# Full Perceiver decoder layer in raw Bass: chunk-skipping cross-attention, clamped self-attention and an expert-choice FFN with one-hot dispatch and combine

A Trainium2 kernel in raw Bass, reviewed for correctness before it was run.

## The reference

~~~python
import numpy as np
import jax
import jax.numpy as jnp
def _softmax(x, axis=-1):
    return jax.nn.softmax(x, axis=axis)
def _gelu(x):
    return jax.nn.gelu(x, approximate=True)
def _silu(x):
    return jax.nn.silu(x)
def _sigmoid(x):
    return jax.nn.sigmoid(x)
def _layernorm(x, axis=-1, eps=1e-05):
    m = jnp.mean(x, axis=axis, keepdims=True)
    v = jnp.var(x, axis=axis, keepdims=True)
    return (x - m) / jnp.sqrt(v + eps)
def _scatter_add(tgt, idx, src, axis=0):
    return tgt.at[idx].add(src)
def _segment_sum(src, seg, n):
    return jax.ops.segment_sum(src, seg, n)
kernel_name = 'mk_perceiver_d1_seqx_r2_97bf9a'
def setup_inputs(seed: int=0):
    np.random.seed(seed)
    _w = jnp.asarray
    def _rec_inputs():
        import jax
        import jax.numpy as jnp
        _rk = jax.random.key(seed)
        x = -0.0002928 + 1 * jax.random.normal(jax.random.fold_in(_rk, 1), (4, 128, 512), jnp.float32)
        _lenS = 128 - jax.random.randint(jax.random.fold_in(_rk, 7), (4,), 0, max(1, 128 // 4) + 1, jnp.int32)
        _lenS2 = 2048 - jax.random.randint(jax.random.fold_in(_rk, 8), (4,), 0, max(1, 2048 // 4) + 1, jnp.int32)
        _ctx_1024P = jax.random.normal(jax.random.fold_in(_rk, 11), (4, 16, 512), jnp.float32)
        _ctx_1024c = jax.random.dirichlet(jax.random.fold_in(_rk, 511), 0.3 * jnp.ones((16,), jnp.float32), (4, 2048))
        _ctx_1024t = jnp.einsum('bsk,bkd->bsd', _ctx_1024c, _ctx_1024P)
        _ctx_1024t = _ctx_1024t * jax.lax.rsqrt(jnp.mean(jnp.square(_ctx_1024t)) + 1e-12) * 0.953939
        ctx_1024 = -1.39393e-06 + 0.999914 * (_ctx_1024t + 0.3 * jax.random.normal(jax.random.fold_in(_rk, 611), (4, 2048, 512), jnp.float32))
        fside_BxS2_0 = 0.0132156 + 1.00766 * jax.random.normal(jax.random.fold_in(_rk, 12), (4, 2048), jnp.float32)
        _validS = jnp.arange(128)[None, :] < _lenS[:, None]
        _validS2 = jnp.arange(2048)[None, :] < _lenS2[:, None]
        _causal = jnp.tril(jnp.ones((128, 128), dtype=bool))
        mask_BxS2_bk0 = jnp.logical_not(jnp.broadcast_to(_validS2[:, :], (4, 2048)))
        return (x, ctx_1024, fside_BxS2_0, mask_BxS2_bk0)
    x, ctx_1024, fside_BxS2_0, mask_BxS2_bk0 = _rec_inputs()
    def _L0_xattn_setup():
        import jax, jax.numpy as jnp
        import numpy as np
        EMBED_DIM = 512
        NUM_HEADS = 16
        HEAD_DIM = EMBED_DIM // NUM_HEADS
        B, SQ, SK = (2, 1024, 1024)
        key = jax.random.key(seed)
        ks = jax.random.split(key, 10)
        s = 1.0 / np.sqrt(EMBED_DIM)
        return {'tgt': jax.random.normal(ks[0], (B, SQ, EMBED_DIM), jnp.float32), 'mem': jax.random.normal(ks[1], (B, SK, EMBED_DIM), jnp.float32), 'attn_bias': jax.random.normal(ks[2], (B, SK), jnp.float32), 'memory_key_padding_mask': jax.random.randint(ks[3], (B, SK), 0, 2).astype(bool), 'Wq_w': jax.random.normal(ks[4], (EMBED_DIM, EMBED_DIM), jnp.float32) * s, 'Wq_b': jnp.zeros((EMBED_DIM,), jnp.float32), 'Wkv_w': jax.random.normal(ks[5], (2 * EMBED_DIM, EMBED_DIM), jnp.float32) * s, 'Wkv_b': jnp.zeros((2 * EMBED_DIM,), jnp.float32), 'out_w': jax.random.normal(ks[6], (EMBED_DIM, EMBED_DIM), jnp.float32) * s, 'out_b': jnp.zeros((EMBED_DIM,), jnp.float32)}
    _L0_xattn_all = _L0_xattn_setup()
    _L0_xattn_in = {k: v for k, v in _L0_xattn_all.items() if k in ('Wq_w', 'Wq_b', 'Wkv_w', 'Wkv_b', 'out_w', 'out_b')}
    del _L0_xattn_all
    def _L0_attn_setup():
        import jax, jax.numpy as jnp
        import numpy as np
        B, T, D, H = (2, 1024, 512, 16)
        DH = D // H
        EPS = 1e-07
        HI = 1.0 - 1e-07
        def _clamp(x):
            return jnp.clip(x, EPS, HI)
        def _clamp_nan(x):
            return jnp.nan_to_num(jnp.clip(x, EPS, HI), nan=0.0)
        key = jax.random.key(seed)
        ks = jax.random.split(key, 9)
        s = 0.02
        return {'hidden_states': jax.random.normal(ks[0], (B, T, D), jnp.float32), 'Wq': jax.random.normal(ks[1], (D, D), jnp.float32) * s, 'bq': jax.random.normal(ks[2], (D,), jnp.float32) * s, 'Wk': jax.random.normal(ks[3], (D, D), jnp.float32) * s, 'bk': jax.random.normal(ks[4], (D,), jnp.float32) * s, 'Wv': jax.random.normal(ks[5], (D, D), jnp.float32) * s, 'bv': jax.random.normal(ks[6], (D,), jnp.float32) * s, 'Wo': jax.random.normal(ks[7], (D, D), jnp.float32) * s, 'bo': jax.random.normal(ks[8], (D,), jnp.float32) * s}
    _L0_attn_all = _L0_attn_setup()
    _L0_attn_in = {k: v for k, v in _L0_attn_all.items() if k in ('Wq', 'bq', 'Wk', 'bk', 'Wv', 'bv', 'Wo', 'bo')}
    del _L0_attn_all
    def _L0_ffn_setup():
        import jax, jax.numpy as jnp
        import numpy as np
        N, T, D = (4, 2048, 512)
        NUM_EXPERTS = 8
        EXPERT_CAP = 2.0
        MLP_RATIO = 4
        HIDDEN = MLP_RATIO * D
        key = jax.random.key(seed)
        k1, k2, k3, k4 = jax.random.split(key, 4)
        x = jax.random.normal(k1, (N, T, D), dtype=jnp.float32)
        gate_w = jax.random.truncated_normal(k2, -2.0, 2.0, (D, NUM_EXPERTS), dtype=jnp.float32) * 0.02
        w1 = jax.random.normal(k3, (NUM_EXPERTS, D, HIDDEN), dtype=jnp.float32) * 0.02
        w2 = jax.random.normal(k4, (NUM_EXPERTS, HIDDEN, D), dtype=jnp.float32) * 0.02
        return {'x': x, 'gate_w': gate_w, 'w1': w1, 'w2': w2}
    _L0_ffn_all = _L0_ffn_setup()
    _L0_ffn_in = {k: v for k, v in _L0_ffn_all.items() if k in ('gate_w', 'w1', 'w2')}
    del _L0_ffn_all
    return {'x': x, 'ctx_1024': ctx_1024, 'fside_BxS2_0': fside_BxS2_0, 'mask_BxS2_bk0': mask_BxS2_bk0, 'L0_xattn_Wq_w': _L0_xattn_in['Wq_w'], 'L0_xattn_Wq_b': _L0_xattn_in['Wq_b'], 'L0_xattn_Wkv_w': _L0_xattn_in['Wkv_w'], 'L0_xattn_Wkv_b': _L0_xattn_in['Wkv_b'], 'L0_xattn_out_w': _L0_xattn_in['out_w'], 'L0_xattn_out_b': _L0_xattn_in['out_b'], 'L0_attn_Wq': _L0_attn_in['Wq'], 'L0_attn_bq': _L0_attn_in['bq'], 'L0_attn_Wk': _L0_attn_in['Wk'], 'L0_attn_bk': _L0_attn_in['bk'], 'L0_attn_Wv': _L0_attn_in['Wv'], 'L0_attn_bv': _L0_attn_in['bv'], 'L0_attn_Wo': _L0_attn_in['Wo'], 'L0_attn_bo': _L0_attn_in['bo'], 'L0_ffn_gate_w': _L0_ffn_in['gate_w'], 'L0_ffn_w1': _L0_ffn_in['w1'], 'L0_ffn_w2': _L0_ffn_in['w2']}
def reference(x, ctx_1024, fside_BxS2_0, mask_BxS2_bk0, L0_xattn_Wq_w, L0_xattn_Wq_b, L0_xattn_Wkv_w, L0_xattn_Wkv_b, L0_xattn_out_w, L0_xattn_out_b, L0_attn_Wq, L0_attn_bq, L0_attn_Wk, L0_attn_bk, L0_attn_Wv, L0_attn_bv, L0_attn_Wo, L0_attn_bo, L0_ffn_gate_w, L0_ffn_w1, L0_ffn_w2):
    import jax
    import jax.numpy as jnp
    def _L0_xattn_ref(tgt, mem, attn_bias, memory_key_padding_mask, Wq_w, Wq_b, Wkv_w, Wkv_b, out_w, out_b):
        import jax, jax.numpy as jnp
        import numpy as np
        EMBED_DIM = 512
        NUM_HEADS = 16
        HEAD_DIM = EMBED_DIM // NUM_HEADS
        B, SQ, SK = (2, 1024, 1024)
        b, sq, _ = tgt.shape
        sk = mem.shape[1]
        q = (tgt @ Wq_w.T + Wq_b).reshape(b, sq, NUM_HEADS, HEAD_DIM)
        kv = (mem @ Wkv_w.T + Wkv_b).reshape(b, sk, 2, NUM_HEADS, HEAD_DIM)
        k, v = (kv[:, :, 0], kv[:, :, 1])
        scale = 1.0 / np.sqrt(HEAD_DIM)
        scores = jnp.einsum('bthd,bshd->bhts', q, k * scale)
        scores = scores + attn_bias[:, None, None, :]
        pad = jnp.where(memory_key_padding_mask, 0.0, -jnp.inf).astype(scores.dtype)
        scores = scores + pad[:, None, None, :]
        attn = jax.nn.softmax(scores, axis=-1)
        ctx = jnp.einsum('bhts,bshd->bthd', attn, v)
        out = ctx.reshape(b, sq, EMBED_DIM) @ out_w.T + out_b
        return out
    def _L0_attn_ref(hidden_states, Wq, bq, Wk, bk, Wv, bv, Wo, bo):
        import jax, jax.numpy as jnp
        import numpy as np
        B, T, D, H = (2, 1024, 512, 16)
        DH = D // H
        EPS = 1e-07
        HI = 1.0 - 1e-07
        def _clamp(x):
            return jnp.clip(x, EPS, HI)
        def _clamp_nan(x):
            return jnp.nan_to_num(jnp.clip(x, EPS, HI), nan=0.0)
        b, t, d = hidden_states.shape
        scaling = DH ** (-0.5)
        def heads(x):
            return x.reshape(b, t, H, DH).transpose(0, 2, 1, 3)
        q = _clamp_nan(heads((hidden_states @ Wq.T + bq) * scaling))
        k = _clamp_nan(heads(hidden_states @ Wk.T + bk))
        v = _clamp_nan(heads(hidden_states @ Wv.T + bv))
        attn_weights = _clamp(jnp.einsum('bhtd,bhsd->bhts', q, k))
        attn_probs = _clamp(jax.nn.softmax(attn_weights, axis=-1))
        attn_out = _clamp(jnp.einsum('bhts,bhsd->bhtd', attn_probs, v))
        attn_out = attn_out.transpose(0, 2, 1, 3).reshape(b, t, d)
        return _clamp_nan(attn_out @ Wo.T + bo)
    def _L0_ffn_ref(x, gate_w, w1, w2):
        import jax, jax.numpy as jnp
        import numpy as np
        N, T, D = (4, 2048, 512)
        NUM_EXPERTS = 8
        EXPERT_CAP = 2.0
        MLP_RATIO = 4
        HIDDEN = MLP_RATIO * D
        x = x.astype(jnp.float32)
        n, t, d = x.shape
        k = int(EXPERT_CAP * t / NUM_EXPERTS)
        scores = jnp.einsum('ntd,de->nte', x, gate_w)
        probs = jax.nn.softmax(scores, axis=-1)
        probs = jnp.transpose(probs, (0, 2, 1))
        g, m = jax.lax.top_k(probs, k)
        xin = jax.vmap(lambda xb, mb: xb[mb])(x, m)
        h = jax.nn.gelu(jnp.einsum('nekd,edf->nekf', xin, w1))
        h = jnp.einsum('nekf,efd->nekd', h, w2)
        weighted = g[..., None] * h
        flat_idx = (m + jnp.arange(n, dtype=m.dtype)[:, None, None] * t).reshape(-1)
        out = jnp.zeros((n * t, d), dtype=jnp.float32).at[flat_idx].add(weighted.reshape(-1, d))
        out = out.reshape(n, t, d)
        return out.astype(jnp.bfloat16)
    x = x + _L0_xattn_ref(_layernorm(x, axis=-1), ctx_1024, fside_BxS2_0, mask_BxS2_bk0, L0_xattn_Wq_w, L0_xattn_Wq_b, L0_xattn_Wkv_w, L0_xattn_Wkv_b, L0_xattn_out_w, L0_xattn_out_b)
    x = x + _L0_attn_ref(_layernorm(x, axis=-1), L0_attn_Wq, L0_attn_bq, L0_attn_Wk, L0_attn_bk, L0_attn_Wv, L0_attn_bv, L0_attn_Wo, L0_attn_bo)
    x = x + _L0_ffn_ref(_layernorm(x, axis=-1), L0_ffn_gate_w, L0_ffn_w1, L0_ffn_w2)
    return x
_drawn_inputs = setup_inputs
def setup_inputs(seed=0):
    import zlib
    import numpy as np
    out = dict(_drawn_inputs(seed))
    spreads = {'L0_xattn_Wq_b': (0.0, 0.392), 'L0_xattn_Wkv_b': (0.0, 0.1), 'L0_xattn_out_b': (0.0, 0.1)}
    factors = {'L0_attn_Wq': 8.0,
     'L0_attn_bq': 8.0,
     'L0_attn_Wk': 8.0,
     'L0_attn_bk': 8.0,
     'L0_attn_bv': 8.0,
     'L0_attn_bo': 5.032}
    for name, (base, spread) in spreads.items():
        noise = np.random.default_rng([zlib.crc32(name.encode()), seed]).standard_normal(out[name].shape)
        drawn = base * np.exp(spread * noise) if base else spread * noise
        out[name] = jnp.asarray(drawn.astype(out[name].dtype))
    for name, factor in factors.items():
        out[name] = (out[name] * factor).astype(out[name].dtype)
    return out
~~~

## The kernel

A first version; none has passed the check yet.

The kernel runs the whole layer on one core with hand-placed semaphores. On chip it builds a table of the context chunks that hold an attended key, plus each batch's last chunk, then loops over only those chunks with an online softmax. Clamped self-attention follows, with all sixteen heads in row-tiled matmuls. The expert FFN picks 32 tokens per expert with `max`/`match_replace`, gathers and scatters them through one-hot matmuls, and streams the expert weights through two buffer pairs, one of which reuses the attention weights' space.

~~~python
from contextlib import ExitStack
import concourse.bass as bass
from concourse import mybir
ALU = mybir.AluOpType
ACT = mybir.ActivationFunctionType
AX = mybir.AxisListType
F32 = mybir.dt.float32
BF16 = mybir.dt.bfloat16
I32 = mybir.dt.int32
U8 = mybir.dt.uint8
P = 128
B, T, D = 4, 128, 512
SK = 2048
H, DH = 16, 32
KC = D // P
NCH = SK // P
NJ = B * NCH
STRIPS = P // DH
E, F = 8, 2048
CAP = 2 * T // E
FC = F // P
HV = DH + 1
MASKED = 1.0e30
EPS_LN = 1e-5
LO, HI = 1e-7, 1.0 - 1e-7
SCALE = DH ** -0.5
def decoder_layer(nc, x, ctx_t, key_bias, key_mask, wq, bq, wk, bk, wv, bv, wo, bo,
                  sq, sbq, sk, sbk, sv, sbv, so, sbo, gate, w1, w2, out):
    with ExitStack() as ctx:
        def sb(name, shape, dt=F32):
            return ctx.enter_context(nc.sbuf_tensor(name, shape, dt))
        def sem(name):
            return ctx.enter_context(nc.semaphore(name))
        att_w = sb("att_w", [P, 8, KC, D])
        wq_s, wk_s, wv_s, wo_s, sq_s, sk_s, sv_s, so_s = (att_w[:, i] for i in range(8))
        ffn_a = sb("ffn_a", [P, 2, KC * F])
        flat = att_w[:].rearrange("p a k n -> p (a k n)").rearrange("p (i n) -> p i n", i=2)
        w1_s = [ffn_a[:, 0, :].rearrange("p (k f) -> p k f", k=KC), flat[:, 0, :].rearrange("p (k f) -> p k f", k=KC)]
        w2_s = [ffn_a[:, 1, :].rearrange("p (c n) -> p c n", c=FC), flat[:, 1, :].rearrange("p (c n) -> p c n", c=FC)]
        x_s = sb("x_s", [P, B, D])
        norm = sb("norm", [P, B, D])
        tr = sb("tr", [P, KC, B * T])
        qk = sb("qk", [P, 2, B, KC, T])
        qt, kt2 = qk[:, 0], qk[:, 1]
        big_a = sb("big_a", [P, H, P])
        big_b = sb("big_b", [P, H, P])
        state = sb("state", [P, B, H, HV])
        run_max = sb("run_max", [P, B, H])
        ctx_s = sb("ctx_s", [P, KC, P])
        kt_s = sb("kt_s", [P, KC, P])
        q_now = sb("q_now", [P, KC, T])
        v_s = sb("v_s", [P, B, H, HV])
        bv_b = sb("bv_b", [P, D])
        bo_b = sb("bo_b", [P, D])
        sbv_b = sb("sbv_b", [P, D])
        sbo_b = sb("sbo_b", [P, D])
        cols = sb("cols", [P, 4, KC])
        gate_s = sb("gate_s", [P, KC, E])
        ident = sb("ident", [P, P])
        bias3 = sb("bias3", [P, P], BF16)
        ones3 = sb("ones3", [P, P], BF16)
        mc = sb("mc", [P, H])
        mnew = sb("mnew", [P, H])
        negm = sb("negm", [P, H])
        mdiff = sb("mdiff", [P, H])
        alpha = sb("alpha", [P, H])
        norm_c = sb("norm_c", [P, B, H])
        stats = sb("stats", [P, B, 6])
        aggr = sb("aggr", [P, B, 2])
        rstd = sb("rstd", [P, B])
        minus_half = sb("minus_half", [P, B])
        mask_s = sb("mask_s", [NJ, P], U8)
        kb_s = sb("kb_s", [NJ, P])
        kb_m = sb("kb_m", [NJ, P])
        kb_3 = sb("kb_3", [NJ, 3, P], BF16)
        idx = sb("idx", [NJ, 8])
        tri = sb("tri", [NJ, NJ])
        slots = sb("slots", [NJ, NJ + 1])
        pick = sb("pick", [NJ, NJ + 1])
        table = sb("table", [1, 2 * (NJ + 1) + 1], I32)
        gsm = sb("gsm", [P, 4, B * E])
        gred = sb("gred", [P, 4, B])
        prob_t = ctx_s[0:B * E, 0]
        work = ctx_s[0:B * E, 1:3]
        top8 = sb("top8", [B * E, 8])
        chosen = kt_s[0:B * E, 0:3]
        slot_t = sb("slot_t", [P, B * E])
        iota_s = sb("iota_s", [P, CAP])
        onehot = big_b[:].rearrange("p h k -> p (h k)")[:, 0:B * E * CAP].rearrange("p (b e s) -> p b e s", b=B, e=E)
        weighted = big_a[:].rearrange("p h k -> p (h k)")[:, 0:B * E * CAP].rearrange("p (e b s) -> p e b s", b=B, e=E)
        xin = qk[:].rearrange("p i b k t -> p (i b k t)").rearrange("p (k e n) -> p k e n", k=KC, e=E)
        spare = state[:].rearrange("p b h d -> p (b h d)")
        back = spare[:, 0:E * T].rearrange("p (e t) -> p e t", e=E)
        y_s = spare[:, E * T:E * T + 2 * D].rearrange("p (i n) -> p i n", i=2)
        back_now = sb("back_now", [P, 2, T])
        h_s = tr[:].rearrange("p k n -> p (k n)").rearrange("p (c n) -> p c n", c=FC)
        rounded = big_b[:].rearrange("p h k -> p (h k)").bitcast(BF16)[:, 0:B * D].rearrange("p (b n) -> p b n", b=B)
        ps = ctx.enter_context(nc.psum_tensor("ps", [P, 4, 512], F32))
        pk = ctx.enter_context(nc.psum_tensor("pk", [P, 512], F32))
        pv = ctx.enter_context(nc.psum_tensor("pv", [P, 512], F32))
        po = ctx.enter_context(nc.psum_tensor("po", [P, 2, 512], F32))
        banks = [ps[:, 0], ps[:, 1], ps[:, 2], ps[:, 3], pk[:], pv[:], po[:, 0], po[:, 1]]
        rows3 = nc.dram_tensor("rows3", [NJ, 3, P], BF16, kind="Internal").ap()
        in_mask, in_x, in_kv, in_q, in_o, in_s, in_gate, in_cols = (sem(f"in_{n}") for n in (
            "mask", "x", "kv", "q", "o", "s", "gate", "cols"))
        rows_out = sem("rows_out")
        consts = sem("consts")
        act_ok = sem("act_ok"); place_mm = sem("place_mm"); place_ok = sem("place_ok")
        pick_ok = sem("pick_ok"); table_mm = sem("table_mm"); table_ok = sem("table_ok"); rows_ok = sem("rows_ok")
        ctx_in = sem("ctx_in"); bias_in = sem("bias_in"); k_mm = sem("k_mm"); v_mm = sem("v_mm")
        k_out = sem("k_out"); v_out = sem("v_out"); s_mm = sem("s_mm"); q_staged = sem("q_staged")
        negm_ok = sem("negm_ok"); alpha_ok = sem("alpha_ok"); p_ok = sem("p_ok"); pt_mm = sem("pt_mm")
        pt_dve = sem("pt_dve"); pt_act = sem("pt_act"); pv_mm = sem("pv_mm"); summed = sem("summed")
        loop_dve = sem("loop_dve")
        var_ok = sem("var_ok"); rstd_ok = sem("rstd_ok")
        dchain = sem("dchain"); pchain = sem("pchain")
        normed = [sem(f"normed{i}") for i in range(5)]
        tr_mm = [sem(f"tr_mm{i}") for i in range(5)]
        tr_dve = [sem(f"tr_dve{i}") for i in range(5)]
        tr_act = [sem(f"tr_act{i}") for i in range(5)]
        q_mm = sem("q_mm"); q_out = sem("q_out")
        o_mm = sem("o_mm"); o_out = sem("o_out")
        q2_mm = sem("q2_mm"); k2_mm = sem("k2_mm"); v2_mm = sem("v2_mm")
        q2_act = sem("q2_act"); q2_out = sem("q2_out"); k2_out = sem("k2_out"); v2_out = sem("v2_out")
        s2_mm = sem("s2_mm"); s2_clamped = sem("s2_clamped"); e2_ok = sem("e2_ok"); pv2_mm = sem("pv2_mm"); pv2_out = sem("pv2_out")
        o2_mm = sem("o2_mm"); o2_out = sem("o2_out")
        g_mm = sem("g_mm"); g_sub = sem("g_sub"); g_exp = sem("g_exp"); g_ok = sem("g_ok"); pt_g = sem("pt_g")
        slot_ok = sem("slot_ok"); slot_mm = sem("slot_mm"); onehot_ok = sem("onehot_ok"); weighted_ok = sem("weighted_ok")
        xin_mm = sem("xin_mm"); xin_dve = sem("xin_dve"); xin_act = sem("xin_act")
        back_mm = sem("back_mm"); back_ok = sem("back_ok")
        a_in = sem("a_in"); b_in = sem("b_in")
        h_mm = sem("h_mm"); h_ok = sem("h_ok"); y_mm = sem("y_mm"); y_ok = sem("y_ok")
        staged = sem("staged"); sc_mm = sem("sc_mm")
        rounded_ok = sem("rounded_ok"); res_ok = sem("res_ok"); stored = sem("stored")
        def chunk_j(eng, t):
            return eng.value_load(table[0:1, bass.ds(t, 1)], min_val=0, max_val=NJ - 1)
        def chunk_b(eng, t):
            return eng.value_load(table[0:1, bass.ds(t + (NJ + 1), 1)], min_val=0, max_val=B - 1)
        def last_chunk(eng):
            eng.wait_ge(table_ok, 2)
            return eng.value_load(table[0:1, 2 * (NJ + 1):2 * (NJ + 1) + 1], min_val=B - 1, max_val=NJ - 1)
        block = ctx.enter_context(nc.Block())
        @block.sync
        def _(sp):
            sp.dma_start(mask_s[:], key_mask).then_inc(in_mask, 16)
            sp.dma_start(kb_s[:], key_bias).then_inc(in_mask, 16)
            sp.dma_start(x_s[:], x.rearrange("b t d -> t b d")).then_inc(in_x, 16)
            sp.dma_start(wk_s, wk.rearrange("(k p) n -> p k n", p=P)).then_inc(in_kv, 16)
            sp.dma_start(wv_s, wv.rearrange("(k p) n -> p k n", p=P)).then_inc(in_kv, 16)
            for i, v in enumerate((bq, bk, sbq, sbk)):
                sp.dma_start(cols[:, i, :], v).then_inc(in_cols, 16)
            sp.dma_start(bv_b[:], bv.partition_broadcast(P)).then_inc(in_cols, 16)
            sp.dma_start(wq_s, wq.rearrange("(k p) n -> p k n", p=P)).then_inc(in_q, 16)
            sp.wait_ge(rows_ok, 1)
            sp.dma_start(rows3, kb_3[:]).then_inc(rows_out, 16)
            last = last_chunk(sp)
            sp.wait_ge(rows_out, 16)
            sp.wait_ge(consts, 6)
            with sp.Fori(0, last + 1) as t:
                j = chunk_j(sp, t)
                sp.wait_ge(v_mm, t)
                sp.dma_start(ctx_s[:], ctx_t[bass.ds(j, 1)].rearrange("a p k n -> (a p) k n")).then_inc(ctx_in, 16)
                sp.wait_ge(s_mm, t)
                sp.dma_start(bias3[0:3, :], rows3[bass.ds(j, 1)].rearrange("a r n -> (a r) n")).then_inc(bias_in, 16)
            sp.dma_start(wo_s, wo.rearrange("(k p) n -> p k n", p=P)).then_inc(in_o, 16)
            sp.dma_start(bo_b[:], bo.partition_broadcast(P)).then_inc(in_o, 16)
            for w, s in ((sq, sq_s), (sk, sk_s), (sv, sv_s), (so, so_s)):
                sp.dma_start(s, w.rearrange("(k p) n -> p k n", p=P)).then_inc(in_s, 16)
            sp.dma_start(sbv_b[:], sbv.partition_broadcast(P)).then_inc(in_s, 16)
            sp.dma_start(sbo_b[:], sbo.partition_broadcast(P)).then_inc(in_s, 16)
            sp.dma_start(gate_s[:], gate.rearrange("(k p) e -> p k e", p=P)).then_inc(in_gate, 16)
            sp.wait_ge(o2_mm, B)
            sp.dma_start(w1_s[1], w1[1].rearrange("(k p) f -> p k f", p=P)).then_inc(b_in, 16)
            sp.dma_start(w2_s[1], w2[1].rearrange("(c p) n -> p c n", p=P)).then_inc(b_in, 16)
            with sp.Fori(1, E // 2) as half_e:
                e = half_e * 2
                for par, landed in ((0, a_in), (1, b_in)):
                    sp.wait_ge(h_mm, (e + (par - 1)) * 4)
                    sp.dma_start(w1_s[par], w1[bass.ds(e + par, 1)].rearrange("a (k p) f -> p (a k) f", p=P)).then_inc(landed, 16)
                    sp.wait_ge(y_mm, e + (par - 1))
                    sp.dma_start(w2_s[par], w2[bass.ds(e + par, 1)].rearrange("a (c p) n -> p (a c) n", p=P)).then_inc(landed, 16)
            for b in range(B):
                sp.wait_ge(res_ok, b + 1)
                sp.dma_start(out[b], x_s[:, b]).then_inc(stored, 16)
            sp.wait_ge(stored, 16 * B)
        @block.gpsimd
        def _(pool):
            g = nc.gpsimd
            def inverse_roots(i):
                pool.wait_ge(var_ok, i + 1)
                g.tensor_tensor(rstd[:], rstd[:], minus_half[:], ALU.pow).then_inc(rstd_ok, 1)
            g.memset(ident[:], 0.0).then_inc(pchain, 1)
            g.memset(minus_half[:], -0.5).then_inc(pchain, 1)
            g.memset(tri[:], 1.0).then_inc(pchain, 1)
            g.memset(ones3[:], 0.0).then_inc(pchain, 1)
            g.iota(idx[:, 0:1], pattern=[[0, 1]], base=0, channel_multiplier=1,
                   allow_small_or_imprecise_dtypes=True).then_inc(consts, 1)
            g.iota(slots[:], pattern=[[1, NJ + 1]], base=0, channel_multiplier=0,
                   allow_small_or_imprecise_dtypes=True).then_inc(consts, 1)
            g.iota(iota_s[:], pattern=[[1, CAP]], base=1, channel_multiplier=0,
                   allow_small_or_imprecise_dtypes=True).then_inc(consts, 1)
            pool.wait_ge(pchain, 4)
            g.affine_select(out=ident[:], in_=ident[:], compare_op=ALU.not_equal, fill=1.0, base=0,
                            pattern=[[-1, P]], channel_multiplier=1).then_inc(consts, 1)
            g.affine_select(out=tri[:], in_=tri[:], compare_op=ALU.is_gt, fill=0.0, base=0,
                            pattern=[[1, NJ]], channel_multiplier=-1).then_inc(consts, 1)
            g.memset(bias3[:], 0.0).then_inc(consts, 1)
            g.memset(ones3[0:3, :], 1.0).then_inc(consts, 1)
            g.memset(idx[:, 5:6], 1.0).then_inc(consts, 1)
            g.memset(v_s[:, :, :, DH:HV], 1.0).then_inc(consts, 1)
            g.memset(state[:], 0.0).then_inc(consts, 1)
            g.memset(run_max[:], -MASKED).then_inc(consts, 1)
            inverse_roots(0)
            last = last_chunk(pool)
            pool.wait_ge(q_out, 4)
            with pool.Fori(0, last + 1) as t:
                b = chunk_b(pool, t)
                pool.wait_ge(s_mm, t)
                g.tensor_copy(q_now[:], qt[:, bass.ds(b, 1)].rearrange("p a k n -> p (a k) n")).then_inc(q_staged, 1)
            inverse_roots(1)
            inverse_roots(2)
            pool.wait_ge(back_ok, 2)
            for par in range(2):
                g.tensor_copy(back_now[:, par, :], back[:, par, :]).then_inc(staged, 1)
            with pool.Fori(1, E // 2) as half_e:
                e = half_e * 2
                for par in range(2):
                    pool.wait_ge(sc_mm, e + (par - 1))
                    g.tensor_copy(back_now[:, par, :], back[:, bass.ds(e + par, 1), :].rearrange("p a n -> p (a n)")).then_inc(staged, 1)
        @block.scalar
        def _(act):
            a = nc.scalar
            act.dma_start(w1_s[0], w1[0].rearrange("(k p) f -> p k f", p=P)).then_inc(a_in, 16)
            act.dma_start(w2_s[0], w2[0].rearrange("(c p) n -> p c n", p=P)).then_inc(a_in, 16)
            def transposed(i):
                for c in (1, 3):
                    act.wait_ge(tr_mm[i], c + 1)
                    a.copy(tr[:, c], ps[:, c]).then_inc(tr_act[i], 1)
            def k_evacuate(t):
                act.wait_ge(k_mm, t + 1)
                for c in range(KC):
                    ins = a.activation(kt_s[:, c], pk[:, c * P:(c + 1) * P], ACT.Identity, bias=cols[:, 1, c:c + 1])
                ins.then_inc(k_out, 1)
            def softmax_chunk(t, more):
                act.wait_ge(negm_ok, 2 * t + 2)
                act.wait_ge(summed, t)
                a.activation(alpha[:], mdiff[:], ACT.Exp).then_inc(alpha_ok, 1)
                for c in range(STRIPS):
                    for g in range(KC):
                        h = c * KC + g
                        ins = a.activation(big_a[:, h], ps[:, c, g * P:(g + 1) * P], ACT.Exp, bias=negm[:, h:h + 1])
                    ins.then_inc(p_ok, 1)
                if more:
                    k_evacuate(t + 1)
                act.wait_ge(pt_mm, 4 * t + 4)
                a.copy(big_b[:, 3 * KC:4 * KC].rearrange("p h k -> p (h k)"), ps[:, 3]).then_inc(pt_act, 1)
            transposed(0)
            last = last_chunk(act)
            act.wait_ge(in_cols, 80)
            k_evacuate(0)
            with act.Fori(0, last) as t:
                softmax_chunk(t, True)
            softmax_chunk(last, False)
            transposed(1)
            transposed(2)
            for c in range(KC):
                act.wait_ge(q2_mm, c + 1)
                a.activation(qt[:, :, c], ps[:, c].rearrange("p (b t) -> p b t", b=B), ACT.Identity,
                             bias=cols[:, 2, c:c + 1]).then_inc(q2_act, 1)
            for c in range(KC):
                act.wait_ge(k2_mm, c + 1)
                a.activation(kt2[:, :, c], banks[4 + c].rearrange("p (b t) -> p b t", b=B), ACT.Identity,
                             bias=cols[:, 3, c:c + 1]).then_inc(q2_act, 1)
            for u in range(2 * B):
                half = big_a if u % 2 == 0 else big_b
                act.wait_ge(s2_clamped, u + 1)
                a.activation(half[:, 8:16], half[:, 0:8], ACT.Exp).then_inc(e2_ok, 1)
            transposed(3)
            transposed(4)
            act.wait_ge(g_sub, 1)
            a.activation(gsm[:, 2], gsm[:, 1], ACT.Exp).then_inc(g_exp, 1)
            for i in range(4):
                c = 2 * i + 1
                act.wait_ge(xin_mm, c + 1)
                a.copy(xin[:, c % 4].rearrange("p e (b s) -> p b e s", b=B)[:, 2 * (c // 4):2 * (c // 4) + 2],
                       banks[c].rearrange("p (b e s) -> p b e s", b=2, e=E)).then_inc(xin_act, 1)
            with act.Fori(0, E) as e:
                for q in range(4):
                    act.wait_ge(h_mm, e * 4 + q + 1)
                    act.wait_ge(y_mm, e)
                    a.activation(h_s[:, 4 * q:4 * q + 4].rearrange("p c n -> p (c n)"), (pk, pv)[q % 2][:],
                                 ACT.Gelu_apprx_tanh).then_inc(h_ok, 1)
        @block.vector
        def _(dve):
            v = nc.vector
            links = [0]
            ln_count = [0]
            def link(ins):
                ins.then_inc(dchain, 1)
                links[0] += 1
                dve.wait_ge(dchain, links[0])
            def layer_norm(i):
                for b in range(B):
                    ins = v.bn_stats(stats[:, b], x_s[:, b])
                link(ins)
                for b in range(B):
                    ins = v.bn_aggr(aggr[:, b], stats[:, b])
                link(ins)
                v.tensor_scalar(rstd[:], aggr[:, :, 1], EPS_LN, None, ALU.add).then_inc(var_ok, 1)
                ln_count[0] += 1
                dve.wait_ge(rstd_ok, ln_count[0])
                for b in range(B):
                    v.tensor_scalar(norm[:, b], x_s[:, b], aggr[:, b, 0:1], rstd[:, b:b + 1],
                                    ALU.subtract, ALU.mult).then_inc(normed[i], 1)
            def transposed(i):
                for c in (0, 2):
                    dve.wait_ge(tr_mm[i], c + 1)
                    v.tensor_copy(tr[:, c], ps[:, c]).then_inc(tr_dve[i], 1)
            def heads(ap):
                return ap.rearrange("p (g j d) -> p j g d", j=STRIPS, d=DH)
            dve.wait_ge(in_mask, 32)
            dve.wait_ge(consts, 11)
            v.tensor_reduce(idx[:, 3:4], mask_s[:], AX.X, ALU.max)
            link(v.tensor_scalar(idx[:, 2:3], idx[:, 0:1], float(NCH), None, ALU.is_ge))
            for b in range(2, B):
                link(v.scalar_tensor_tensor(idx[:, 2:3], idx[:, 0:1], float(b * NCH), idx[:, 2:3], ALU.is_ge, ALU.add))
            link(v.scalar_tensor_tensor(idx[:, 1:2], idx[:, 2:3], -float(NCH), idx[:, 0:1], ALU.mult, ALU.add))
            link(v.tensor_scalar(idx[:, 6:7], idx[:, 1:2], float(NCH - 1), None, ALU.is_equal))
            v.tensor_tensor(idx[:, 7:8], idx[:, 3:4], idx[:, 6:7], ALU.max).then_inc(act_ok, 1)
            link(v.tensor_scalar(kb_m[:], mask_s[:], 1.0, MASKED, ALU.subtract, ALU.mult))
            link(v.tensor_tensor(kb_m[:], kb_m[:], kb_s[:], ALU.add))
            link(v.tensor_copy(kb_3[:, 0], kb_m[:]))
            link(v.tensor_tensor(kb_m[:], kb_m[:], kb_3[:, 0], ALU.subtract))
            link(v.tensor_copy(kb_3[:, 1], kb_m[:]))
            link(v.tensor_tensor(kb_m[:], kb_m[:], kb_3[:, 1], ALU.subtract))
            v.tensor_copy(kb_3[:, 2], kb_m[:]).then_inc(rows_ok, 1)
            dve.wait_ge(place_mm, 1)
            link(v.tensor_copy(idx[:, 4:5], pv[0:NJ, 0:1]))
            v.tensor_scalar(pick[:], slots[:], idx[:, 4:5], idx[:, 7:8], ALU.is_equal, ALU.mult).then_inc(pick_ok, 1)
            dve.wait_ge(table_mm, 1)
            n_at = 2 * (NJ + 1)
            v.tensor_copy(table[:, 0:n_at], pv[0:1, 0:n_at]).then_inc(table_ok, 1)
            v.tensor_scalar(table[:, n_at:n_at + 1], pv[0:1, n_at:n_at + 1], -1.0, None, ALU.add).then_inc(table_ok, 1)
            dve.wait_ge(in_x, 16)
            layer_norm(0)
            transposed(0)
            dve.wait_ge(in_cols, 80)
            for c in range(KC):
                dve.wait_ge(q_mm, c + 1)
                v.tensor_scalar(qt[:, :, c], ps[:, c].rearrange("p (b t) -> p b t", b=B), cols[:, 0, c:c + 1],
                                SCALE, ALU.add, ALU.mult).then_inc(q_out, 1)
            def v_evacuate(t):
                dve.wait_ge(v_mm, t + 1)
                v.tensor_tensor(v_s[:, 0].rearrange("p (j g) d -> p j g d", j=STRIPS)[:, :, :, 0:DH],
                                heads(pv[:]), heads(bv_b[:]), ALU.add).then_inc(v_out, 1)
            def softmax_chunk(t, more):
                b = chunk_b(dve, t)
                rm = run_max[:, bass.ds(b, 1)].rearrange("p a h -> p (a h)")
                st = state[:, bass.ds(b, 1)].rearrange("p a h d -> p (a h) d")
                dve.wait_ge(s_mm, t + 1)
                v.tensor_reduce(mc[:], ps[:].rearrange("p c (g k) -> p (c g) k", k=P), AX.X, ALU.max).then_inc(loop_dve, 1)
                dve.wait_ge(loop_dve, 4 * t + 1)
                v.tensor_tensor(mnew[:], mc[:], rm, ALU.max).then_inc(loop_dve, 1)
                dve.wait_ge(loop_dve, 4 * t + 2)
                v.tensor_scalar(negm[:], mnew[:], -1.0, None, ALU.mult).then_inc(negm_ok, 1)
                v.tensor_tensor(mdiff[:], rm, mnew[:], ALU.subtract).then_inc(negm_ok, 1)
                dve.wait_ge(negm_ok, 2 * t + 2)
                v.tensor_tensor(rm, mc[:], rm, ALU.max).then_inc(loop_dve, 1)
                dve.wait_ge(alpha_ok, t + 1)
                v.tensor_tensor(st, st, alpha[:].unsqueeze(2).broadcast_to([P, H, HV]), ALU.mult).then_inc(loop_dve, 1)
                for c in range(3):
                    dve.wait_ge(pt_mm, 4 * t + c + 1)
                    v.tensor_copy(big_b[:, c * KC:(c + 1) * KC].rearrange("p h k -> p (h k)"), ps[:, c]).then_inc(pt_dve, 1)
                dve.wait_ge(pv_mm, t + 1)
                dve.wait_ge(loop_dve, 4 * t + 4)
                for c in range(2):
                    half = st[:, 8 * c:8 * c + 8]
                    ins = v.tensor_tensor(half, half, po[:, c, 0:8 * HV].rearrange("p (h d) -> p h d", d=HV), ALU.add)
                ins.then_inc(summed, 1)
                if more:
                    v_evacuate(t + 1)
            last = last_chunk(dve)
            v_evacuate(0)
            with dve.Fori(0, last) as t:
                softmax_chunk(t, True)
            softmax_chunk(last, False)
            dve.wait_ge(summed, last + 1)
            link(v.tensor_scalar(norm_c[:], run_max[:], -0.1 * MASKED, None, ALU.is_gt))
            link(v.tensor_tensor(run_max[:], norm_c[:], state[:, :, :, DH], ALU.mult))
            link(v.reciprocal(run_max[:], run_max[:]))
            link(v.tensor_tensor(norm_c[:], norm_c[:], run_max[:], ALU.mult))
            for b in range(B):
                v.tensor_tensor(heads(norm[:, b]), state[:, b].rearrange("p (j g) d -> p j g d", j=STRIPS)[:, :, :, 0:DH],
                                norm_c[:, b].rearrange("p (j g) -> p j g", j=STRIPS).unsqueeze(3).broadcast_to([P, STRIPS, KC, DH]),
                                ALU.mult).then_inc(normed[1], 1)
            dve.wait_ge(in_o, 32)
            for b in range(B):
                ins = v.tensor_tensor(x_s[:, b], x_s[:, b], bo_b[:], ALU.add)
            link(ins)
            transposed(1)
            for b in range(B):
                dve.wait_ge(o_mm, b + 1)
                ins = v.tensor_tensor(x_s[:, b], x_s[:, b], ps[:, b], ALU.add)
                ins.then_inc(o_out, 1)
            dve.wait_ge(o_out, B)
            layer_norm(2)
            transposed(2)
            for c in range(KC):
                dve.wait_ge(q2_act, c + 1)
                link(v.tensor_scalar(qt[:, :, c], qt[:, :, c], SCALE, LO, ALU.mult, ALU.max))
                v.tensor_scalar(qt[:, :, c], qt[:, :, c], HI, None, ALU.min).then_inc(q2_out, 1)
            for c in range(KC):
                dve.wait_ge(q2_act, KC + c + 1)
                v.tensor_scalar(kt2[:, :, c], kt2[:, :, c], LO, HI, ALU.max, ALU.min).then_inc(k2_out, 1)
            dve.wait_ge(in_s, 96)
            for b in range(B):
                dve.wait_ge(v2_mm, b + 1)
                dst = v_s[:, b].rearrange("p (j g) d -> p j g d", j=STRIPS)[:, :, :, 0:DH]
                link(v.tensor_tensor(dst, heads(ps[:, b]), heads(sbv_b[:]), ALU.add))
                v.tensor_scalar(dst, dst, LO, HI, ALU.max, ALU.min).then_inc(v2_out, 1)
            def clamp_scores(u):
                half = big_a if u % 2 == 0 else big_b
                dve.wait_ge(s2_mm, u + 1)
                v.tensor_scalar(half[:, 0:8].rearrange("p h k -> p (h k)"),
                                ps[:, 2 * (u % 2):2 * (u % 2) + 2].rearrange("p c n -> p (c n)"),
                                LO, HI, ALU.max, ALU.min).then_inc(s2_clamped, 1)
            def normalise(u):
                b, c = u // 2, u % 2
                o3 = po[:, c, 0:8 * HV].rearrange("p (h d) -> p h d", d=HV)
                dve.wait_ge(pv2_mm, u + 1)
                if u:
                    dve.wait_ge(pv2_out, u)
                link(v.reciprocal(mc[:, 0:8], o3[:, :, DH]))
                dst = heads(norm[:, b])[:, 2 * c:2 * c + 2]
                ins = v.tensor_tensor(dst, o3[:, :, 0:DH].rearrange("p (j g) d -> p j g d", j=2),
                                      mc[:, 0:8].rearrange("p (j g) -> p j g", j=2).unsqueeze(3).broadcast_to([P, 2, KC, DH]),
                                      ALU.mult)
                ins.then_inc(pv2_out, 1)
                if c == 1:
                    dve.wait_ge(pv2_out, u + 1)
                    v.tensor_scalar(norm[:, b], norm[:, b], LO, HI, ALU.max, ALU.min).then_inc(normed[3], 1)
            clamp_scores(0)
            for u in range(2 * B):
                if u + 1 < 2 * B:
                    clamp_scores(u + 1)
                normalise(u)
            transposed(3)
            for b in range(B):
                dve.wait_ge(o2_mm, b + 1)
                link(v.tensor_tensor(norm[:, b], ps[:, b], sbo_b[:], ALU.add))
                link(v.tensor_scalar(norm[:, b], norm[:, b], LO, HI, ALU.max, ALU.min))
                ins = v.tensor_tensor(x_s[:, b], x_s[:, b], norm[:, b], ALU.add)
            link(ins)
            layer_norm(4)
            transposed(4)
            def by_batch(i):
                return gsm[:, i].rearrange("p (b e) -> p b e", b=B)
            def wide(i):
                return gred[:, i].unsqueeze(2).broadcast_to([P, B, E])
            g_psum = pk[:, 0:B * E].rearrange("p (b e) -> p b e", b=B)
            dve.wait_ge(g_mm, 1)
            link(v.tensor_reduce(gred[:, 0], g_psum, AX.X, ALU.max))
            v.tensor_tensor(by_batch(1), g_psum, wide(0), ALU.subtract).then_inc(g_sub, 1)
            dve.wait_ge(g_exp, 1)
            link(v.tensor_reduce(gred[:, 1], by_batch(2), AX.X, ALU.add))
            link(v.reciprocal(gred[:, 2], gred[:, 1]))
            v.tensor_tensor(by_batch(3), by_batch(2), wide(2), ALU.mult).then_inc(g_ok, 1)
            dve.wait_ge(pt_g, 1)
            link(v.tensor_copy(prob_t, pv[0:B * E, 0:T]))
            src = prob_t
            for r in range(CAP // 8):
                link(v.max(top8[:], src))
                link(v.match_replace(work[:, r % 2], top8[:], src, -1.0))
                src = work[:, r % 2]
            link(v.tensor_scalar(chosen[:, 0], src, 0.0, None, ALU.is_lt))
            link(v.memset(chosen[:, 2], 0.0))
            link(v.tensor_tensor_scan(chosen[:, 1], chosen[:, 0], chosen[:, 2], 0.0, ALU.add, ALU.add))
            v.tensor_tensor(chosen[:, 2], chosen[:, 0], chosen[:, 1], ALU.mult).then_inc(slot_ok, 1)
            dve.wait_ge(slot_mm, 1)
            link(v.tensor_copy(slot_t[:], pk[:, 0:B * E]))
            be = "p b e s -> p (b e) s"
            v.tensor_tensor(onehot.rearrange(be), slot_t[:].unsqueeze(2).broadcast_to([P, B * E, CAP]),
                            iota_s[:].unsqueeze(1).broadcast_to([P, B * E, CAP]), ALU.is_equal).then_inc(onehot_ok, 1)
            dve.wait_ge(onehot_ok, 1)
            v.tensor_tensor(weighted.rearrange("p e b s -> p b e s"), onehot,
                            by_batch(3).unsqueeze(3).broadcast_to([P, B, E, CAP]), ALU.mult).then_inc(weighted_ok, 1)
            for i in range(4):
                c = 2 * i
                dve.wait_ge(xin_mm, c + 1)
                v.tensor_copy(xin[:, c % 4].rearrange("p e (b s) -> p b e s", b=B)[:, 2 * (c // 4):2 * (c // 4) + 2],
                              banks[c].rearrange("p (b e s) -> p b e s", b=2, e=E)).then_inc(xin_dve, 1)
            for i in range(2):
                dve.wait_ge(back_mm, i + 1)
                v.tensor_copy(back[:, 4 * i:4 * i + 4].rearrange("p e t -> p (e t)"), (pk, pv)[i][:]).then_inc(back_ok, 1)
            for par in range(2):
                dve.wait_ge(y_mm, par + 1)
                v.tensor_copy(y_s[:, par], po[:, par]).then_inc(y_ok, 1)
            with dve.Fori(1, E // 2) as half_e:
                e = half_e * 2
                for par in range(2):
                    dve.wait_ge(y_mm, e + (par + 1))
                    dve.wait_ge(sc_mm, e + (par - 1))
                    v.tensor_copy(y_s[:, par], po[:, par]).then_inc(y_ok, 1)
            dve.wait_ge(sc_mm, E)
            for b in range(B):
                v.tensor_copy(rounded[:, b], ps[:, b]).then_inc(rounded_ok, 1)
                dve.wait_ge(rounded_ok, b + 1)
                v.tensor_tensor(x_s[:, b], x_s[:, b], rounded[:, b], ALU.add).then_inc(res_ok, 1)
        @block.tensor
        def _(pe):
            mm = nc.tensor.matmul
            def k_project(t):
                pe.wait_ge(ctx_in, t * 16 + 16)
                pe.wait_ge(k_out, t)
                for g in range(KC):
                    for k in range(KC):
                        ins = mm(pk[:, g * P:(g + 1) * P], wk_s[:, k, g * P:(g + 1) * P], ctx_s[:, k], start=k == 0, stop=k == KC - 1)
                ins.then_inc(k_mm, 1)
            def v_project(t):
                pe.wait_ge(v_out, t)
                for k in range(KC):
                    ins = mm(pv[:], ctx_s[:, k], wv_s[:, k], start=k == 0, stop=k == KC - 1)
                ins.then_inc(v_mm, 1)
            def transpose_all(i):
                pe.wait_ge(normed[i], B)
                for c in range(KC):
                    for b in range(B):
                        ins = nc.tensor.transpose(ps[:, c, b * T:(b + 1) * T], norm[:, b, c * P:(c + 1) * P], ident[:])
                    ins.then_inc(tr_mm[i], 1)
            def transposed(i):
                pe.wait_ge(tr_dve[i], 2)
                pe.wait_ge(tr_act[i], 2)
            def project_t(w, dst, done):
                for g in range(KC):
                    for k in range(KC):
                        ins = mm(dst[g], w[:, k, g * P:(g + 1) * P], tr[:, k], start=k == 0, stop=k == KC - 1)
                    ins.then_inc(done, 1)
            def project(w, dst, done):
                for b in range(B):
                    for k in range(KC):
                        ins = mm(dst[b], tr[:, k, b * T:(b + 1) * T], w[:, k], start=k == 0, stop=k == KC - 1)
                    ins.then_inc(done, 1)
            pe.wait_ge(consts, 11)
            pe.wait_ge(act_ok, 1)
            mm(pv[0:NJ, 0:1], tri[:], idx[:, 7:8], start=True, stop=True).then_inc(place_mm, 1)
            pe.wait_ge(pick_ok, 1)
            mm(pv[0:1, 0:NJ + 1], idx[:, 0:1], pick[:], start=True, stop=True)
            mm(pv[0:1, NJ + 1:2 * (NJ + 1)], idx[:, 2:3], pick[:], start=True, stop=True)
            mm(pv[0:1, 2 * (NJ + 1):2 * (NJ + 1) + 1], idx[:, 7:8], idx[:, 5:6], start=True, stop=True).then_inc(table_mm, 1)
            last = last_chunk(pe)
            transpose_all(0)
            transposed(0)
            pe.wait_ge(in_q, 16)
            project_t(wq_s, banks[0:4], q_mm)
            def scores(t):
                pe.wait_ge(bias_in, t * 16 + 16)
                pe.wait_ge(q_staged, t + 1)
                pe.wait_ge(k_out, t + 1)
                pe.wait_ge(pt_dve, t * 3)
                pe.wait_ge(pt_act, t)
                for c in range(STRIPS):
                    mm(ps[:, c].rearrange("p (g k) -> p g k", g=KC), ones3[:], bias3[:].unsqueeze(1).broadcast_to([P, KC, P]),
                       start=True, stop=False, skip_group_check=True)
                for g in range(KC):
                    for c in range(STRIPS):
                        r = slice(c * DH, (c + 1) * DH)
                        ins = mm(ps[:, c, g * P:(g + 1) * P], q_now[r, g], kt_s[r, g], start=False, stop=True, skip_group_check=True)
                ins.then_inc(s_mm, 1)
            def values(t):
                for c in range(STRIPS):
                    pe.wait_ge(p_ok, t * 4 + (c + 1))
                    for g in range(KC):
                        ins = nc.tensor.transpose(ps[:, c, g * P:(g + 1) * P], big_a[:, c * KC + g], ident[:])
                    ins.then_inc(pt_mm, 1)
                pe.wait_ge(v_out, t + 1)
                pe.wait_ge(summed, t)
                for h in range(H):
                    if h % KC == 0 and h < 3 * KC:
                        pe.wait_ge(pt_dve, t * 3 + (h // KC + 1))
                    if h == 3 * KC:
                        pe.wait_ge(pt_act, t + 1)
                    ins = mm(po[:, h // 8, (h % 8) * HV:(h % 8 + 1) * HV], big_b[:, h], v_s[:, 0, h], start=True, stop=True)
                ins.then_inc(pv_mm, 1)
            pe.wait_ge(in_kv, 32)
            pe.wait_ge(q_out, 4)
            k_project(0)
            v_project(0)
            with pe.Fori(0, last) as t:
                scores(t)
                k_project(t + 1)
                v_project(t + 1)
                values(t)
            scores(last)
            values(last)
            transpose_all(1)
            transposed(1)
            pe.wait_ge(in_o, 32)
            project(wo_s, banks[0:4], o_mm)
            transpose_all(2)
            transposed(2)
            pe.wait_ge(in_s, 96)
            pe.wait_ge(summed, last + 1)
            project_t(sq_s, banks[0:4], q2_mm)
            project_t(sk_s, banks[4:8], k2_mm)
            pe.wait_ge(q2_act, KC)
            project(sv_s, banks[0:4], v2_mm)
            def scores2(u):
                b, c0 = u // 2, 2 * (u % 2)
                if u == 0:
                    pe.wait_ge(q2_out, KC)
                    pe.wait_ge(k2_out, KC)
                    pe.wait_ge(v2_out, B)
                if u >= 2:
                    pe.wait_ge(s2_clamped, u - 1)
                for g in range(KC):
                    for c in (c0, c0 + 1):
                        r = slice(c * DH, (c + 1) * DH)
                        ins = mm(ps[:, c, g * P:(g + 1) * P], kt2[r, b, g], qt[r, b, g], start=True, stop=True)
                ins.then_inc(s2_mm, 1)
            def values2(u):
                b, c = u // 2, u % 2
                half = big_a if c == 0 else big_b
                pe.wait_ge(e2_ok, u + 1)
                if u >= 2:
                    pe.wait_ge(pv2_out, u - 1)
                for h in range(8):
                    ins = mm(po[:, c, h * HV:(h + 1) * HV], half[:, 8 + h], v_s[:, b, 8 * c + h], start=True, stop=True)
                ins.then_inc(pv2_mm, 1)
            scores2(0)
            for u in range(2 * B):
                if u + 1 < 2 * B:
                    scores2(u + 1)
                values2(u)
            transpose_all(3)
            transposed(3)
            project(so_s, banks[0:4], o2_mm)
            transpose_all(4)
            transposed(4)
            pe.wait_ge(in_gate, 16)
            for b in range(B):
                for k in range(KC):
                    ins = mm(pk[:, b * E:(b + 1) * E], tr[:, k, b * T:(b + 1) * T], gate_s[:, k], start=k == 0, stop=k == KC - 1)
            ins.then_inc(g_mm, 1)
            pe.wait_ge(g_ok, 1)
            nc.tensor.transpose(pv[0:B * E, 0:T], gsm[:, 3], ident[:]).then_inc(pt_g, 1)
            pe.wait_ge(slot_ok, 1)
            nc.tensor.transpose(pk[:, 0:B * E], chosen[:, 2], ident[0:B * E, 0:B * E]).then_inc(slot_mm, 1)
            pe.wait_ge(onehot_ok, 1)
            for c in range(8):
                k, pair = c % 4, c // 4
                for b in (2 * pair, 2 * pair + 1):
                    ins = mm(banks[c][:, (b % 2) * E * CAP:(b % 2 + 1) * E * CAP], norm[:, b, k * P:(k + 1) * P],
                             onehot[:, b].rearrange("p e s -> p (e s)"), start=True, stop=True)
                ins.then_inc(xin_mm, 1)
            pe.wait_ge(weighted_ok, 1)
            pe.wait_ge(xin_dve, 4)
            pe.wait_ge(xin_act, 4)
            for e in range(E):
                ins = nc.tensor.transpose((pk, pv)[e // 4][:, (e % 4) * T:(e % 4 + 1) * T], weighted[:, e].rearrange("p b s -> p (b s)"), ident[:])
                if e % 4 == 3:
                    ins.then_inc(back_mm, 1)
            pe.wait_ge(back_ok, 2)
            def hidden(e, par):
                pe.wait_ge((a_in, b_in)[par], (e - par) * 16 + 32)
                for q in range(4):
                    if q >= 2 or not isinstance(e, int) or e > 0:
                        pe.wait_ge(h_ok, e * 4 + (q - 1))
                    for f in range(4 * q, 4 * q + 4):
                        for k in range(KC):
                            ins = mm((pk, pv)[q % 2][:, (f % 4) * P:(f % 4 + 1) * P], w1_s[par][:, k, f * P:(f + 1) * P],
                                     xin[:, k, bass.ds(e, 1)].rearrange("p a n -> p (a n)"), start=k == 0, stop=k == KC - 1)
                    ins.then_inc(h_mm, 1)
            def expert_out(e, par):
                if not isinstance(e, int) or e >= 2:
                    pe.wait_ge(y_ok, e - 1)
                for f in range(FC):
                    if f % 4 == 0:
                        pe.wait_ge(h_ok, e * 4 + (f // 4 + 1))
                    ins = mm(po[:, par], h_s[:, f], w2_s[par][:, f], start=f == 0, stop=f == FC - 1)
                ins.then_inc(y_mm, 1)
            def scatter(e, par):
                pe.wait_ge(staged, e + 1)
                pe.wait_ge(y_ok, e + 1)
                for b in range(B):
                    r = slice(b * CAP, (b + 1) * CAP)
                    first = isinstance(e, int) and e == 0
                    ins = mm(ps[:, b], back_now[r, par], y_s[r, par], start=first, stop=False, skip_group_check=True)
                ins.then_inc(sc_mm, 1)
            def pair(e, first):
                hidden(e, 0)
                if not first:
                    scatter(e - 1, 1)
                expert_out(e, 0)
                hidden(e + 1, 1)
                scatter(e, 0)
                expert_out(e + 1, 1)
            pair(0, True)
            with pe.Fori(1, E // 2) as half_e:
                e = half_e * 2
                pair(e, False)
            scatter(E - 1, 1)
_INS = ["x", "ctx_t", "key_bias", "key_mask", "wq", "bq", "wk", "bk", "wv", "bv", "wo", "bo",
        "sq", "sbq", "sk", "sbk", "sv", "sbv", "so", "sbo", "gate", "w1", "w2"]
def kernel(**inputs):
    import numpy as np
    import concourse.bacc as bacc
    from concourse.bass_utils import run_bass_kernel_spmd
    a = {k: np.asarray(v) for k, v in inputs.items()}
    def columns(v):
        return v.reshape(KC, P).T
    kv_w, kv_b = a["L0_xattn_Wkv_w"], a["L0_xattn_Wkv_b"]
    laid = {
        "x": a["x"],
        "ctx_t": a["ctx_1024"].reshape(NJ, P, KC, P).transpose(0, 3, 2, 1),
        "key_bias": a["fside_BxS2_0"].reshape(NJ, P),
        "key_mask": a["mask_BxS2_bk0"].reshape(NJ, P),
        "wq": a["L0_xattn_Wq_w"].T, "bq": columns(a["L0_xattn_Wq_b"]),
        "wk": kv_w[:D].T, "bk": columns(kv_b[:D]),
        "wv": kv_w[D:].T, "bv": kv_b[D:],
        "wo": a["L0_xattn_out_w"].T, "bo": a["L0_xattn_out_b"],
        "sq": a["L0_attn_Wq"].T, "sbq": columns(a["L0_attn_bq"]),
        "sk": a["L0_attn_Wk"].T, "sbk": columns(a["L0_attn_bk"]),
        "sv": a["L0_attn_Wv"].T, "sbv": a["L0_attn_bv"],
        "so": a["L0_attn_Wo"].T, "sbo": a["L0_attn_bo"],
        "gate": a["L0_ffn_gate_w"], "w1": a["L0_ffn_w1"], "w2": a["L0_ffn_w2"],
    }
    nc = bacc.Bacc("TRN2", target_bir_lowering=False, num_devices=1, dynamic_dma_scratch_size=1024)
    arrays, args = {}, []
    for name in _INS:
        v = np.ascontiguousarray(laid[name])
        arrays[f"in_{name}"] = v
        args.append(nc.dram_tensor(f"in_{name}", v.shape, mybir.dt.from_np(v.dtype), kind="ExternalInput").ap())
    args.append(nc.dram_tensor("out", (B, T, D), F32, kind="ExternalOutput").ap())
    decoder_layer(nc, *args)
    r = run_bass_kernel_spmd(nc, [arrays], core_ids=[0])
    return r.results[0]["out"]
~~~

## The check

The check is the build for the chip, then a run in the instruction-level simulator with its race detector on. The run must end, and the outputs must be finite and agree with the reference within bounds. The ways it can end:

A. it passes
B. a data race: two accesses to the same memory (SBUF, PSUM or DRAM) that nothing orders, a PSUM bank conflict among them
C. a semaphore race: a wait that different increments can meet, or an increment or clear that is not ordered with a wait and can change what the wait sees
D. deadlock or hang: instructions wait on each other for ever, whether the build finds the cycle, the simulator stops, or the run times out
E. NaN or inf turns up in an output or on the way
F. wrong values: finite, but they differ from the reference by more than the check allows
G. a read of memory that was never written or still holds another tile's data, or an access out of bounds
H. the build refuses the kernel: no space, an operand or instruction that the hardware rules do not allow, or a check of the builder such as low-precision accumulation
I. the chip stops the program with an error

## The review, before the run

**Least trusted: the combine weights.** `weighted` is a view `"p (e b s) -> p e b s"`, shape [128, 8, 4, 32]. `onehot` is `"p (b e s) -> p b e s"`, shape [128, 4, 8, 32], and `by_batch(3)...broadcast_to([P, B, E, CAP])` has the same order. The product is written through `weighted.rearrange("p e b s -> p e b s")`, an identity that leaves the output expert-major while both inputs are batch-major.

If operands are matched by element count (1024 per partition on each side), the stream is stored linearly. Block (e, b) at position 4e+b receives the input block with 8b'+e' = 4e+b. Only (0,0) and (7,3) map to themselves, so 30 of 32 blocks are wrong. For example, expert 0, batch 1 receives the mask and gate of batch 0, expert 1.

PE then transposes `weighted[:, e].rearrange("p b s -> p (b s)")` as expert-major, and `scatter` uses rows `b*CAP` for batch b. Expert outputs therefore reach the wrong tokens with the wrong gates. Gather is unaffected, since it uses `onehot[:, b]` directly. All values stay finite.

Size: pre-activation std is about 0.45, expert output about 0.24, gate about 0.2, so the FFN term is about 0.07 against an output of order 1.5. The error is several percent, above any sensible fp32 bound. If the builder demands equal shapes, it refuses here instead.

**Space.** SBUF adds up to about 227.0 kB per partition against 229376 − 1024 = 228352. It is tight but fits if the scratch setting is per partition. PSUM uses 4+1+1+2 = 8 banks. About 100 semaphores are used.

**Chunk table.** `tri` gives an exclusive prefix count, and `pick` places j and b. `consts` receives exactly 11 increments. `table_ok` 2 precedes every `value_load`. Safe.

**Chunk loop.**
- `ctx_s` is refilled after `v_mm >= t`, and `bias3` and `q_now` after `s_mm >= t`.
- `ps` is rewritten after `pt_dve >= 3t` and `pt_act >= t`.
- `pk` is guarded by `k_out`, `pv` by `v_out`, `po` by `summed`.
- `loop_dve` gets 4 increments per trip, matching 4t+1, 4t+2 and 4t+4.
- `state` read-after-write across trips is ordered through `summed` → ACT → `alpha_ok`.
- Each row strip c writes only bank c.

Masked keys get about −1e30 and exp gives 0. A fully masked batch would be NaN in the reference as well.

**Self-attention.** `scores2` waits for `s2_clamped >= u-1`, and `values2` for `pv2_out >= u-1`. Reuse of `big_a` and `big_b` is ordered through `normalise(u-2)`. Head order j*4+g agrees in `heads`, `v_s` and `po`. Omitting the clamp on probabilities is harmless: scores lie in [0,1] over 128 keys.

**Layer norms.** `var_ok` and `rstd_ok` reach 1, 2, 3 in step with the three `inverse_roots` calls. bn_stats over 512 elements and the biased variance match the reference.

**Top-k.** Four rounds of 8 give CAP = 32. The scan numbers slots 1..32, matching `iota_s` with base 1.

**FFN pipeline.**
- Weight waits are `(e-par)*16+32`: 32, 64, 96, 128. Refills wait for `h_mm` and `y_mm` of the previous user, and attention weights are overwritten only after `o2_mm >= 4`.
- `hidden` waits for `h_ok >= 4e+q-1`, so pk and pv alternate safely.
- ACT waits for `y_mm >= e` before rewriting `h_s`.
- `y_s` and `back_now` wait for `sc_mm >= e+par-1`.
- There are eight scatters and the final wait is `sc_mm, E`. `start=True` is used only for expert 0, which suits PSUM written-bits as the Trainium skill's PSUM page describes them.

No cycle was found. Rounding to bf16 before the final add matches the reference.

**Other build risks.** These are the boolean mask passing through `from_np` as uint8, `pow` on GpSimd, and the shape mismatch above.

A 0.03, B 0.04, C 0.02, D 0.02, E 0.02, F 0.49, G 0.02, H 0.35, I 0.01

Forecast: F.

## The result

The version passed the check.

## Why

There is no earlier try and no run with a part left out, so the pass is the only evidence. It shows that on these inputs the race detector reported nothing and the outputs were within the bounds. The causes below come from the code.

**Combine weights.** `weighted` lies expert-major, `"p (e b s) -> p e b s"`. DVE writes it through `weighted.rearrange("p e b s -> p b e s")`, which has the [P, B, E, CAP] order of `onehot` and of `by_batch(3)`. Block (b, e) lands at position 4e+b, so PE's `weighted[:, e].rearrange("p b s -> p (b s)")` puts batch b in rows 32b to 32b+31. These are the rows `scatter` reads with `slice(b * CAP, (b + 1) * CAP)`. Without the swap, 30 of the 32 blocks would be misplaced, or the shapes refused (not run).

**Chunk loop.** Scores and transposed probabilities share the four `ps` banks; the probabilities before the transpose are in `big_a`. `scores(t)` waits for `pt_dve, t * 3` and `pt_act, t`, so all four transposed banks have been copied out. The transpose into bank c waits for `p_ok, t * 4 + (c + 1)`, which follows the exps of that bank. Those exps wait for `negm_ok`, which follows DVE's max over `ps`. A `p_ok` wait one lower would let PE overwrite scores that ACT still reads.

**Refills.** The context DMA waits for `v_mm, t` and the bias DMA for `s_mm, t`. PE has already waited for each earlier load's full count, so two loads on `ctx_in`, or two on `bias_in`, never share a partial count. The first bias DMA also waits for `consts, 6`; the sixth increment is the memset of `bias3`.

**`loop_dve`.** It gains four per trip, and the waits 4t+1, 4t+2 and 4t+4 name distinct increments of one engine.

**Score accumulation.** One `start=True` bias matmul covers each whole bank. The strip matmuls add with `start=False`, and strip c writes only bank c. A `start=True` on a strip matmul would lose the bias and with it the mask.

**Self-attention halves.** `clamp_scores(u + 1)` follows `normalise(u - 1)`, which waited for `pv2_mm, u`. By then PE has read that half and ACT has finished its exp.

**Expert pipeline.** With par = 0 and e = 2, SP refills w1 after `h_mm` 4 and w2 after `y_mm` 1; PE then waits for `a_in` 64. From the second expert on, `hidden` at q = 0 waits for `h_ok` 4e−1, the evacuation of the last use of `pk`. ACT rewrites `h_s` only after `y_mm, e`. The attention weights are overwritten after `o2_mm, B`, when `so_s`, the last of them, has been read.

**Space.** The SBUF tensors add up to 226,996 bytes per partition, before padding, out of 229,376. PSUM uses all eight banks.

**Numerics.** The key bias is split into three bf16 rows, and masked keys at about −1e30 give exp 0. The final bf16 rounding of the FFN term is the reference's own.

The omitted clamp of the self-attention probabilities cannot matter: clamped scores lie in [0, 1] over 128 keys, so each probability lies between about 0.003 and 0.021. Not settled: the margin to the bounds, which is not printed. The build did accept the boolean mask input and `ALU.pow` on GpSimd.

## On a chip

The Trainium skill's ScalarE page gives exp a budget of 400 ULP, and on other inputs close gate probabilities could then rank differently from the reference in the top-32 choice. PSUM bank collisions are a hardware error by the PSUM page; the code orders the sharing of each bank by semaphores, but no chip run is shown.

## The review in hindsight

The forecast was F, with 0.03 on a pass. The step that went wrong is the quotation "written through `weighted.rearrange("p e b s -> p e b s")`, an identity that leaves the output expert-major". The line in the kernel reads `weighted.rearrange("p e b s -> p b e s")`, with b before e on the right. The permutation that the review found missing is there.

What was concluded from that step followed from a misread string: the 30 misplaced blocks, the error of several percent, and whatever part of the 0.35 on a refusal rested on the shapes. Writing out the shape of each operand from the line itself, [128, 4, 8, 32] for all three, would have closed the suspicion. An identity rearrange has no purpose, which was a reason to read the string again.

The rest held. The counts for `consts`, `loop_dve`, `ctx_s`, `ps`, the weight waits and the self-attention halves agree with the code and with the pass. The byte total was right as well, and the other build risks it listed did not come true.

## What to carry to other kernels

When a view is permuted between a producer and its consumer, write down the shape and stride order of every operand from the exact rearrange string, then follow one off-diagonal block to the line that reads it. Before resting a forecast on one line, compare the quotation with the source character by character. In hand-synchronised loops, count the increments per trip and check that each refill of a buffer is issued only after the consumer has waited for the full count of that buffer's load before and has finished reading it.
